# A change to a kernel

A Trainium2 kernel in raw Bass. Each change is traced through the code before it is run; then its result is given, and at the end why.

## The inputs

From the reference program:

~~~python
kernel_name = 'mk_decoder_preln_d1_seqx_r4_d61a82'
~~~

The reference program's inputs, by name, type and shape:

~~~text
x: float32 [8, 100, 256]
ctx_768: float32 [8, 361, 192]
L0_attn_a_logit: float32 [256]
L0_attn_W_dx: float32 [272, 256]
L0_attn_b_dx: float32 [256]
L0_attn_W_x: float32 [272, 256]
L0_attn_b_x: float32 [256]
L0_attn_W_gx: float32 [256, 256]
L0_attn_b_gx: float32 [256]
L0_attn_W_ga: float32 [256, 256]
L0_attn_b_ga: float32 [256]
L0_attn_W_o: float32 [256, 256]
L0_attn_b_o: float32 [256]
L0_xattn_Wq: float32 [256, 256]
L0_xattn_bq: float32 [256]
L0_xattn_Wk: float32 [192, 256]
L0_xattn_bk: float32 [256]
L0_xattn_Wv: float32 [192, 256]
L0_xattn_bv: float32 [256]
L0_xattn_Wo: float32 [256, 256]
L0_xattn_bo: float32 [256]
L0_ffn_Wg: float32 [256, 8]
L0_ffn_bg: float32 [8]
L0_ffn_W1: float32 [8, 256, 1024]
L0_ffn_b1: float32 [8, 1024]
L0_ffn_W2: float32 [8, 1024, 256]
L0_ffn_b2: float32 [8, 256]
~~~

## The kernel

This version passes the check below. Parts that the changes do not touch are left out, as marked.

~~~python
from contextlib import ExitStack
import concourse.bass as bass
import numpy as np
from concourse import mybir
F32 = mybir.dt.float32
F32R = mybir.dt.float32r
BF16 = mybir.dt.bfloat16
U32 = mybir.dt.uint32
ALU = mybir.AluOpType
ACT = mybir.ActivationFunctionType
AX = mybir.AxisListType
B, S, D = 8, 100, 256
C, DC = 361, 192
E, F, TOPK = 8, 1024, 2
PE_DIM = 16
CAP = -(-12 * B * S * TOPK // (10 * E))
HD = 32
EPS = 1e-5
P = 128
KD, KF = D // P, F // P
T = B * S
NG, GB = 2, B // 2
GT = GB * S
NC = 3
CR = -(-C // NC)
CP = NC * CR
CE = C + 1
DA = DC + 1
DB = DA - P
HR = CAP // 2
NH = 2 * E
KB = TOPK * B
OUT_ROWS = T + CAP
NQ = 5
RAW = 4
SCALE = 1.0 / float(np.sqrt(HD))
C_ID = 0
C_LM = C_ID + P
C_ONE = C_LM + S
C_MASK = C_ONE + P
C_EXP = C_MASK + P
C_TOKH = C_EXP + P
C_TOKL = C_TOKH + KB
C_ROW = C_TOKL + KB
C_SPARE = C_ROW + HR
C_ALL = C_SPARE + NH
V_LOGIT, V_BGX, V_BGA, V_BQ, V_BV, V_B1 = 0, 2, 4, 6, 8, 10
V_ALL = V_B1 + E * KF
R_PE, R_WX, R_WDX, R_BO = 0, S, S + D, S + 2 * D
R_ALL = S + 3 * D
L_X, L_DX, L_GX, L_GA, L_O = range(5)
A_WQ, A_WK, A_WV, A_WO = 0, D, D + DA, D + DA + DC
A_ALL = A_WO + D
def layer_kernel(nc, x, consts, vectors, rows, w_lru, w_att, y_turned, y_rows, wg, bg, w1, w2, b2,
                 xn_dram, out):
    with ExitStack() as ctx, ExitStack() as front:
        def sb(name, shape, dt=F32, where=ctx):
            return where.enter_context(nc.sbuf_tensor(name, shape, dt))
        def sem(name):
            return ctx.enter_context(nc.semaphore(name))
        bank = [ctx.enter_context(nc.psum_tensor(f"bank{i}", [P, 512], F32)) for i in range(8)]
        cst = sb("cst", [P, C_ALL])
        vec = sb("vec", [P, V_ALL])
        x_sb = sb("x_sb", [S, B, D])
        xn_sb = sb("xn_sb", [S, B, D])
# ... lines 66 to 72 left out
        bg_sb = sb("bg_sb", [S, E])
        raw = [sb(f"raw{i}", [P, KF * D]) for i in range(RAW)]
        w1_hi, w1_lo, w2_hi, w2_lo = ([None, None] for _ in range(4))
        def split_slot(i):
            w1_hi[i] = sb(f"w1_hi{i}", [P, KD, F], F32R)
            w1_lo[i] = sb(f"w1_lo{i}", [P, KD, F], F32R)
            w2_hi[i] = sb(f"w2_hi{i}", [P, KF, D], F32R)
            w2_lo[i] = sb(f"w2_lo{i}", [P, KF, D], F32R)
        split_slot(0)
        def fb(name, shape, dt=F32):
            return sb(name, shape, dt, front)
# ... lines 84 to 97 left out
        ga = fb("ga", [P, 2, T])
        rt = fb("rt", [P, 2, T])
        bvb = fb("bvb", [P, KD, S])
        m_sb = fb("m_sb", [P, KD, DA])
        qb = fb("qb", [P, 2])
        qbs = fb("qbs", [P, 2])
        wvo = fb("wvo", [P, 2, D])
        brow = fb("brow", [S, D])
        qT = fb("qT", [P, 2, T])
        probs = fb("probs", [S, 2, CP])
        pT = fb("pT", [CR, 2, NC * S])
        zT = fb("zT", [P, 2, 2, S])
        nmax = fb("nmax", [S, B])
        psums = fb("psums", [S, B])
        rsum = fb("rsum", [S, B])
        front.close()
        split_slot(1)
        lg = sb("lg", [S, B, E])
        top = sb("top", [S, B, 8])
        topi = sb("topi", [S, B, 8], U32)
        dlog = sb("dlog", [S, B])
        e2 = sb("e2", [S, B])
        den = sb("den", [S, B])
        gate = sb("gate", [S, KB])
        chosen = sb("chosen", [S, KB])
        hot = sb("hot", [S, E, KB], BF16)
        cum = sb("cum", [S, E * KB])
        pos = sb("pos", [S, E * KB])
        kept = sb("kept", [S, E, KB], BF16)
        posk = sb("posk", [S, E, KB])
        own = sb("own", [S, KB])
        low = sb("low", [S, KB], BF16)
        ishi = sb("ishi", [S, KB], BF16)
        hoth = sb("hoth", [S, E, 2, KB], BF16)
        tokq = sb("tokq", [S, NQ, KB], BF16)
        rhs = sb("rhs", [S, NQ, NH, KB], BF16)
        hotl = sb("hotl", [S, HR, KB], BF16)
        rows_b = sb("rows_b", [S, HR, KB], BF16)
        lm_b = sb("lm_b", [S, S], BF16)
        one_b = sb("one_b", [S, S], BF16)
        slot_gate = sb("slot_gate", [HR, NH])
        slot_tok = sb("slot_tok", [HR, NH])
        put_idx = sb("put_idx", [HR, NH], U32)
        get_idx = sb("get_idx", [HR, NH], U32)
        xe = sb("xe", [HR, 2, 2, D])
        xeT_hi = [sb(f"xeT_hi{i}", [P, KD, CAP], F32R) for i in range(2)]
        xeT_lo = [sb(f"xeT_lo{i}", [P, KD, CAP], F32R) for i in range(2)]
        hid = sb("hid", [P, KF, CAP])
        hid_hi = [sb(f"hid_hi{i}", [P, KF, CAP], F32R) for i in range(2)]
        hid_lo = [sb(f"hid_lo{i}", [P, KF, CAP], F32R) for i in range(2)]
        y_sb = sb("y_sb", [HR, 2, 2, D])
        ident = cst[:, C_ID:C_ID + P]
        ones = cst[:, C_ONE:C_ONE + P]
        ld_x = [sem(f"ld_x{g}") for g in range(NG)]
        ld_small, ld_rows, ld_lru, ld_att, ld_yT, ld_yr, ld_moe = (
            sem(n) for n in ("ld_small", "ld_rows", "ld_lru", "ld_att", "ld_yT", "ld_yr", "ld_moe"))
        ld_raw = [sem(f"ld_raw{i}") for i in range(RAW)]
        st_xn, st_out = sem("st_xn"), sem("st_out")
        v_chain, a_chain, p_chain = sem("v_chain"), sem("a_chain"), sem("p_chain")
        var_ready, rstd_ready, xn_ready = sem("var_ready"), sem("rstd_ready"), sem("xn_ready")
        nlog_ready, elog_ready, ae_ready, sin_ready = (
            sem(n) for n in ("nlog_ready", "elog_ready", "ae_ready", "sin_ready"))
        pe_tabs, tabs_ready, xt_ready = sem("pe_tabs"), sem("tabs_ready"), sem("xt_ready")
        bvb_ready = sem("bvb_ready")
        pe_turn, turn0_ready, turn1_ready = sem("pe_turn"), sem("turn0_ready"), sem("turn1_ready")
        pe_xh, xh_ready = sem("pe_xh"), sem("xh_ready")
        pe_setup, setup_ready = sem("pe_setup"), sem("setup_ready")
        pe_gate, gate_ready, sq_ready, rt_ready = (
            sem(n) for n in ("pe_gate", "gate_ready", "sq_ready", "rt_ready"))
        gxh_ready, h_ready = sem("gxh_ready"), sem("h_ready")
        pe_x2, x2_ready, xb_ready = sem("pe_x2"), sem("x2_ready"), sem("xb_ready")
        pe_q, q0_ready, q1_ready = sem("pe_q"), sem("q0_ready"), sem("q1_ready")
        pad_ready = sem("pad_ready")
        pe_score, nmax_ready, probs_ready = sem("pe_score"), sem("nmax_ready"), sem("probs_ready")
        pe_pT, pT_ready, pe_z, z_ready = sem("pe_pT"), sem("pT_ready"), sem("pe_z"), sem("z_ready")
        pe_x3, x3_ready = sem("pe_x3"), sem("x3_ready")
        pe_turn3, turn3_ready, pe_logits, lg_ready = (
            sem(n) for n in ("pe_turn3", "turn3_ready", "pe_logits", "lg_ready"))
        dlog_ready, e2_ready = sem("dlog_ready"), sem("e2_ready")
        hot_ready, pe_count, map_ready, pe_map = (
            sem(n) for n in ("hot_ready", "pe_count", "map_ready", "pe_map"))
        idx_ready = sem("idx_ready")
        w_hi, w_lo = sem("w_hi"), sem("w_lo")
        got = [sem(f"got{i}") for i in range(2)]
        put = sem("put")
        pe_xeT, xe_hi, xe_lo = sem("pe_xeT"), sem("xe_hi"), sem("xe_lo")
        pe_hid, hid_ready, hid_hi_ready, hid_lo_ready = (
            sem(n) for n in ("pe_hid", "hid_ready", "hid_hi_ready", "hid_lo_ready"))
        pe_y, y_ready = sem("pe_y"), sem("y_ready")
        block = ctx.enter_context(nc.Block())
        def tok(g):
            return slice(g * GT, (g + 1) * GT)
        def row_tok(b):
            return slice(b * S, (b + 1) * S)
        def raw_load(eng, u):
            if u >= RAW:
                eng.wait_ge(w_hi, u - RAW + 1)
                eng.wait_ge(w_lo, u - RAW + 1)
            src = (w1 if u % 2 == 0 else w2)[u // 2]
            eng.dma_start(raw[u % RAW][:, :], src).then_inc(ld_raw[u % RAW], 16)
        def split_of(u):
            hi, lo = ((w1_hi, w1_lo), (w2_hi, w2_lo))[u % 2]
            s = (u // 2) % 2
            flat = "p a b -> p (a b)"
            return hi[s][:, :, :].rearrange(flat), lo[s][:, :, :].rearrange(flat)
# ... lines 203 to 234 left out
        def _(pool):
            links = [0]
            def link(ins):
                links[0] += 1
                ins.then_inc(p_chain, 1)
                pool.wait_ge(p_chain, links[0])
            def rstd_of(layer, b):
                pool.wait_ge(var_ready, B * layer + b + 1)
                link(pool.tensor_scalar(veps[:, b:b + 1], mv[:, b, 1:2], EPS, None, ALU.add))
                pool.tensor_tensor(rstd[:, b:b + 1], veps[:, b:b + 1], pw[0:S, 0:1], ALU.pow).then_inc(rstd_ready, 1)
            link(pool.memset(pw[:, :], -0.5))
            link(pool.memset(half[:, :], 0.5))
            pool.wait_ge(ld_small, 32)
            pool.tensor_scalar(nlog[:, :], vec[:, V_LOGIT:V_LOGIT + 2], -1.0, 80.0,
                               ALU.mult, ALU.min).then_inc(nlog_ready, 1)
            for b in range(GB + 2):
# ... lines 251 to 281 left out
                rstd_of(2, b)
            def gather(e):
                if e >= 2:
                    pool.wait_ge(pe_xeT, e - 1)
                for j in range(2):
                    h = 2 * e + j
                    pool.indirect_dma_start(
                        xe[:, e % 2, j, :], None, xn_dram,
                        bass.IndirectOffsetOnAxis(ap=get_idx[:, h:h + 1], axis=0),
                        bounds_check=T - 1, oob_is_err=False).then_inc(got[e % 2], 16)
            def scatter_add(e):
                pool.wait_ge(put, 32 * e) if e else pool.wait_ge(st_out, 48)
                for j in range(2):
                    h = 2 * e + j
                    pool.wait_ge(y_ready, h + 1)
                    pool.indirect_dma_start(
                        out, bass.IndirectOffsetOnAxis(ap=put_idx[:, h:h + 1], axis=0),
                        y_sb[:, e % 2, j, :], None,
                        bounds_check=OUT_ROWS - 1, oob_is_err=True,
                        compute_op=ALU.add).then_inc(put, 16)
            pool.wait_ge(idx_ready, 2)
            pool.wait_ge(st_xn, 32)
            gather(0)
            gather(1)
            gather(2)
            for e in range(E):
                if e + 3 < E:
                    gather(e + 3)
                scatter_add(e)
            pool.wait_ge(put, 32 * E)
        @block.scalar
        def _(act):
            links = [0]
            def link(ins):
                links[0] += 1
                ins.then_inc(a_chain, 1)
                act.wait_ge(a_chain, links[0])
            def turn_evac(n, src):
                act.wait_ge(pe_turn, 2 * n + 2)
                act.activation(xnT[:, 1, tok(n % 2)], src[:, 0:GT], ACT.Copy).then_inc(turn1_ready, 1)
            def turn_pair_evac(p):
                act.wait_ge(pe_turn3, p + 1)
                act.activation(xnT[:, :, 2 * p * S:2 * (p + 1) * S],
                               bank[2 + p % 2][:, 0:2 * KD * S].rearrange("p (k t) -> p k t", k=KD),
                               ACT.Copy).then_inc(turn3_ready, 1)
            def w_high(u):
                act.wait_ge(ld_raw[u % RAW], 16 * (u // RAW + 1))
                if u >= 4:
                    act.wait_ge(pe_hid if u % 2 == 0 else pe_y,
                                (4 if u % 2 == 0 else 2) * (u // 2 - 1))
                act.activation(split_of(u)[0], raw[u % RAW][:, :], ACT.Copy).then_inc(w_hi, 1)
            act.dma_start(rows_sb[:, :], rows).then_inc(ld_rows, 16)
            act.dma_start(vec[:, :], vectors).then_inc(ld_small, 16)
            act.dma_start(wl[:, 0:L_GX, :, :], w_lru[:, 0:L_GX, :, :]).then_inc(ld_lru, 16)
            act.wait_ge(nlog_ready, 1)
            act.activation(nlog[:, :], nlog[:, :], ACT.Exp).then_inc(elog_ready, 1)
            turn_evac(0, bank[1])
            turn_evac(1, bank[1])
            act.wait_ge(pe_setup, 1)
            act.activation(m_sb[:, :, :], bank[6][:, 0:KD * DA], ACT.Copy)
            act.activation(qb[:, 0:1], bank[6][:, 400:401], ACT.Copy)
            act.activation(qb[0:DB, 1:2], bank[6][0:DB, 401:402], ACT.Copy)
            act.activation(qbs[:, 0:1], bank[6][:, 400:401], ACT.Copy, scale=SCALE)
            act.activation(qbs[0:DB, 1:2], bank[6][0:DB, 401:402], ACT.Copy, scale=SCALE).then_inc(setup_ready, 1)
            act.wait_ge(pe_setup, 2)
            act.activation(wvo[:, 0, :], bank[7][:, 0:D], ACT.Copy).then_inc(setup_ready, 1)
            act.activation(wvo[0:DC - P, 1, :], bank[7][0:DC - P, D:2 * D], ACT.Copy).then_inc(setup_ready, 1)
            act.wait_ge(pe_setup, 3)
            act.activation(brow[:, :], bank[0][0:S, 0:D], ACT.Copy).then_inc(setup_ready, 2)
            for g in range(NG):
                for m in range(2):
                    j = 4 * g + 2 * m
                    act.wait_ge(pe_gate, j + 1)
                    act.activation(ga[:, m, tok(g)], bank[j % 4][:, 0:GT], ACT.Sigmoid,
                                   bias=vec[:, V_BGA + m:V_BGA + m + 1]).then_inc(gate_ready, 1)
                    act.wait_ge(pe_gate, j + 2)
                    act.activation(gx[:, m, tok(g)], bank[(j + 1) % 4][:, 0:GT], ACT.Sigmoid,
                                   bias=vec[:, V_BGX + m:V_BGX + m + 1]).then_inc(gate_ready, 1)
                    act.wait_ge(gate_ready, j + 1)
                    act.activation(rt[:, m, tok(g)], ga[:, m, tok(g)], ACT.Square,
                                   scale=ae[:, m:m + 1]).then_inc(sq_ready, 1)
            for n in range(4):
                act.wait_ge(sq_ready, n + 1)
                act.activation(rt[:, n % 2, tok(n // 2)], rt[:, n % 2, tok(n // 2)], ACT.Sqrt,
                               bias=1.0, scale=-1.0).then_inc(rt_ready, 1)
            w_high(0)
            w_high(1)
            def q_evac(g):
                turn_evac(2 + g, bank[1])
                act.wait_ge(pe_q, 2 * g + 2)
                act.activation(qT[0:DB, 1, tok(g)], bank[3][0:DB, 0:GT], ACT.Identity,
                               bias=qbs[0:DB, 1:2], scale=SCALE).then_inc(q1_ready, 1)
            q_evac(0)
            act.wait_ge(pad_ready, 1)
            for b in range(B):
                act.wait_ge(nmax_ready, b + 1)
                if b >= 2:
                    act.wait_ge(pe_pT, b - 1)
                act.activation(probs[:, b % 2, 0:C], bank[4 + b % 2][0:S, 0:C], ACT.Exp,
                               bias=nmax[:, b:b + 1], accum_out=psums[:, b:b + 1]).then_inc(probs_ready, 1)
                act.wait_ge(pe_pT, b + 1)
                if b >= 2:
                    act.wait_ge(pe_z, b - 1)
                act.activation(pT[:, b % 2, :], bank[6][0:CR, 0:NC * S], ACT.Copy).then_inc(pT_ready, 1)
                act.wait_ge(pe_z, b + 1)
                if b >= 2:
                    act.wait_ge(pe_x3, b - 1)
                act.activation(zT[:, b % 2, 0, :], bank[7][:, 0:S], ACT.Copy)
                act.activation(zT[0:DC - P, b % 2, 1, :], bank[7][0:DC - P, S:2 * S],
                               ACT.Copy).then_inc(z_ready, 1)
                if b == 0:
                    q_evac(1)
                if b >= 4 and b % 2 == 0:
                    turn_pair_evac(b // 2 - 2)
            turn_pair_evac(2)
            turn_pair_evac(3)
            act.wait_ge(dlog_ready, 1)
            act.activation(e2[:, :], dlog[:, :], ACT.Exp).then_inc(e2_ready, 1)
            act.wait_ge(pe_logits, 4)
            w_high(2)
            def xe_high(e):
                act.wait_ge(pe_xeT, e + 1)
                if e >= 2:
                    act.wait_ge(pe_hid, 4 * (e - 1))
                act.activation(xeT_hi[e % 2][:, :, :], bank[6 + e % 2][:, 0:KD * CAP],
                               ACT.Copy).then_inc(xe_hi, 1)
            def hidden(e):
                for f in range(KF):
                    act.wait_ge(pe_hid, 4 * e + f // 2 + 1)
                    if e >= 1:
                        act.wait_ge(hid_lo_ready, 2 * (e - 1) + f // 4 + 1)
                    act.activation(hid[:, f, :], bank[f // 2][:, (f % 2) * CAP:(f % 2 + 1) * CAP],
                                   ACT.Gelu_apprx_tanh,
                                   bias=vec[:, V_B1 + e * KF + f:V_B1 + e * KF + f + 1]).then_inc(hid_ready, 1)
                    if f % 4 == 3:
                        act.wait_ge(hid_ready, KF * e + f + 1)
                        if e >= 2:
                            act.wait_ge(pe_y, 2 * (e - 1))
                        act.activation(hid_hi[e % 2][:, f - 3:f + 1, :], hid[:, f - 3:f + 1, :],
                                       ACT.Copy).then_inc(hid_hi_ready, 1)
            xe_high(0)
            xe_high(1)
            hidden(0)
            for e in range(E):
                if e + 2 < E:
                    xe_high(e + 2)
                if e + 1 < E:
                    w_high(2 * (e + 1) + 1)
                if e + 2 < E:
                    w_high(2 * (e + 2))
                if e + 1 < E:
                    hidden(e + 1)
        @block.tensor
        def _(pe):
            def turn(n, banks):
                g = n % 2
                for b in range(GB):
                    pe.wait_ge(xn_ready, B * (n // 2) + g * GB + b + 1)
                    for k in range(KD):
                        mm = pe.transpose(banks[k][:, row_tok(b)], xn_sb[:, g * GB + b, k * P:(k + 1) * P],
                                          ident[0:S, 0:S])
                        if b == GB - 1:
                            mm.then_inc(pe_turn, 1)
            def lru_mm(dst, w, m, rhs_of):
                for k in range(KD):
                    mm = pe.matmul(dst, wl[:, w, k, m * P:(m + 1) * P], rhs_of(k), start=k == 0, stop=k == KD - 1)
                return mm
            pe.wait_ge(ld_rows, 16)
            for m in range(2):
                pe.matmul(bank[7][:, m * S:(m + 1) * S], rows_sb[0:PE_DIM + 1, R_WX + m * P:R_WX + (m + 1) * P],
                          rows_sb[0:PE_DIM + 1, R_PE:R_PE + S], start=True, stop=True)
            pe.matmul(bank[7][0:S, D:2 * D], rows_sb[:, R_PE:R_PE + S], rows_sb[:, R_WDX:R_WDX + D],
                      start=True, stop=True).then_inc(pe_tabs, 1)
            pe.wait_ge(ld_small, 32)
            turn(0, bank[0:2])
            pe.wait_ge(ld_lru, 32)
            def xh_products(g):
                pe.wait_ge(turn0_ready, g + 1)
                pe.wait_ge(turn1_ready, g + 1)
                for m in range(2):
                    lru_mm(bank[2 + 2 * g + m][:, 0:GT], L_X, m, lambda k: xnT[:, k, tok(g)]).then_inc(pe_xh, 1)
            xh_products(0)
            turn(1, bank[0:2])
            xh_products(1)
            pe.wait_ge(ld_att, 16)
            for m in range(KD):
                for k in range(KD):
                    pe.matmul(bank[6][:, m * DA:(m + 1) * DA], wa[:, k, A_WQ + m * P:A_WQ + (m + 1) * P],
                              wa[:, k, A_WK:A_WK + DA], start=k == 0, stop=k == KD - 1)
            for m, n in ((0, P), (1, DB)):
                for k in range(KD):
                    mm = pe.matmul(bank[6][0:n, 400 + m:401 + m], wa[:, k, A_WK + m * P:A_WK + m * P + n],
                                   vec[:, V_BQ + k:V_BQ + k + 1], start=k == 0, stop=k == KD - 1)
            mm.then_inc(pe_setup, 1)
            pe.wait_ge(tabs_ready, 3)
# ... lines 477 to 482 left out
            for k in range(KD):
                pe.matmul(bank[0][0:S, 0:D], bvb[:, k, :], wa[:, k, A_WO:A_WO + D], start=k == 0, stop=False)
            pe.matmul(bank[0][0:S, 0:D], ones[0:1, 0:S], rows_sb[0:1, R_BO:R_BO + D],
                      start=False, stop=True).then_inc(pe_setup, 1)
            def gate_products(g):
                pe.wait_ge(xh_ready, 2 * g + 2)
                for i, (w, m) in enumerate(((L_GA, 0), (L_GX, 0), (L_GA, 1), (L_GX, 1))):
                    j = 4 * g + i
                    if j == 0:
                        pe.wait_ge(setup_ready, 5)
                    if j >= 4:
                        pe.wait_ge(gate_ready, j - 3)
                    lru_mm(bank[i][:, 0:GT], w, m, lambda k: xh[:, k, tok(g)]).then_inc(pe_gate, 1)
            def dx_products(pair):
                for i in range(2):
                    for k in range(KD):
                        pe.matmul(bank[4 + pair][0:S, i * D:(i + 1) * D], xnT[:, k, row_tok(2 * pair + i)],
                                  wl[:, L_DX, k, :], start=(i == 0 and k == 0), stop=False,
                                  skip_group_check=True)
            def h_products(pair):
                pe.wait_ge(h_ready, 2 * (pair // 2) + 2)
                for i in range(2):
                    for k in range(KD):
                        mm = pe.matmul(bank[4 + pair][0:S, i * D:(i + 1) * D], xh[:, k, row_tok(2 * pair + i)],
                                       wl[:, L_O, k, :], start=False, stop=(i == 1 and k == KD - 1),
                                       skip_group_check=True)
                mm.then_inc(pe_x2, 1)
# ... lines 510 to 516 left out
            def q_products(g):
                pe.wait_ge(turn0_ready, 3 + g)
                pe.wait_ge(turn1_ready, 3 + g)
                if g == 1:
                    pe.wait_ge(q0_ready, 1)
                    pe.wait_ge(q1_ready, 1)
                for m, n in ((0, P), (1, DB)):
                    for k in range(KD):
                        mm = pe.matmul(bank[2 + m][0:n, 0:GT], m_sb[:, k, m * P:m * P + n], xnT[:, k, tok(g)],
                                       start=k == 0, stop=k == KD - 1)
                    mm.then_inc(pe_q, 1)
            def scores(b):
                if b >= 2:
                    pe.wait_ge(probs_ready, b - 1)
                else:
                    pe.wait_ge(x2_ready, 4)
                pe.wait_ge(q0_ready, b // GB + 1)
                pe.wait_ge(q1_ready, b // GB + 1)
                for m, n in ((0, P), (1, DB)):
                    mm = pe.matmul(bank[4 + b % 2][0:S, 0:CE], qT[0:n, m, row_tok(b)],
                                   yT[0:n, m, b * CE:(b + 1) * CE], start=m == 0, stop=m == 1)
                mm.then_inc(pe_score, 1)
            def turn_probs(b):
                pe.wait_ge(probs_ready, b + 1)
                if b >= 1:
                    pe.wait_ge(pT_ready, b)
                for c in range(NC):
                    mm = pe.transpose(bank[6][0:CR, c * S:(c + 1) * S], probs[:, b % 2, c * CR:(c + 1) * CR],
                                      ident[0:S, 0:S])
                mm.then_inc(pe_pT, 1)
            def mix(b):
                pe.wait_ge(pT_ready, b + 1)
                if b >= 1:
                    pe.wait_ge(z_ready, b)
                for m, n in ((0, P), (1, DC - P)):
                    for c in range(NC):
                        mm = pe.matmul(bank[7][0:n, m * S:(m + 1) * S], yr[:, b * NC + c, m * P:m * P + n],
                                       pT[:, b % 2, c * S:(c + 1) * S], start=c == 0, stop=c == NC - 1)
                mm.then_inc(pe_z, 1)
            def project(b):
                pe.wait_ge(z_ready, b + 1)
                if b >= 2:
                    pe.wait_ge(x3_ready, b - 1)
                for m, n in ((0, P), (1, DC - P)):
                    mm = pe.matmul(bank[b % 2][0:S, 0:D], zT[0:n, b % 2, m, :], wvo[0:n, m, :],
                                   start=m == 0, stop=m == 1)
                mm.then_inc(pe_x3, 1)
# ... lines 564 to 576 left out
            def logits(p):
                pe.wait_ge(ld_moe, 48)
                pe.wait_ge(turn3_ready, p + 1)
                for i in range(2):
                    for k in range(KD):
                        c = 2 * KD * S + i * E
                        mm = pe.matmul(bank[2 + p % 2][0:S, c:c + E], xnT[:, k, row_tok(2 * p + i)], wg_sb[:, k, :],
                                       start=k == 0, stop=k == KD - 1)
                mm.then_inc(pe_logits, 1)
            pe.wait_ge(gate_ready, 8)
            turn(2, bank[0:2])
            q_products(0)
            pe.wait_ge(ld_yT, 16)
            scores(0)
            scores(1)
            pe.wait_ge(ld_yr, 16)
            for b in range(B):
                turn_probs(b)
                if b + 2 < B:
                    scores(b + 2)
                mix(b)
                if b == 0:
                    turn(3, bank[0:2])
                    q_products(1)
                if b >= 1:
                    project(b - 1)
                if b >= 4 and b % 2 == 0:
                    turn3(b // 2 - 2)
                if b >= 5 and b % 2 == 1:
                    logits((b - 5) // 2)
            project(B - 1)
            turn3(2)
            logits(2)
            turn3(3)
            logits(3)
            pe.wait_ge(hot_ready, 1)
            hots = hot[:, :, :].rearrange("p e k -> p (e k)")
            pe.matmul(bank[5][0:S, 0:P], lm_b[:, :], hots, start=True, stop=True)
            pe.matmul(bank[5][0:S, P:2 * P], one_b[:, :], hots, start=True, stop=True).then_inc(pe_count, 1)
            pe.wait_ge(map_ready, 1)
            for n in range(KB):
                mm = pe.matmul(bank[4][0:HR, 0:NQ * NH], hotl[:, :, n],
                               rhs[:, :, :, n].rearrange("p q h -> p (q h)"), start=n == 0, stop=n == KB - 1)
            mm.then_inc(pe_map, 1)
            def split_mm(dst, a, b, first, last):
                pe.matmul(dst, a[0], b[0], start=first, stop=False)
                pe.matmul(dst, a[0], b[1], start=False, stop=False)
                return pe.matmul(dst, a[1], b[0], start=False, stop=last)
            def turn_rows(e):
                pe.wait_ge(got[e % 2], 32 * (e // 2 + 1))
                if e >= 2:
                    pe.wait_ge(xe_lo, e - 1)
                for k in range(KD):
                    for j in range(2):
                        mm = pe.transpose(bank[6 + e % 2][:, k * CAP + j * HR:k * CAP + (j + 1) * HR],
                                          xe[:, e % 2, j, k * P:(k + 1) * P], ident[0:HR, 0:HR])
                mm.then_inc(pe_xeT, 1)
            def up(e):
                pe.wait_ge(xe_lo, e + 1)
                pe.wait_ge(w_lo, 2 * e + 1)
                s = e % 2
                for f in range(KF):
                    if e >= 1 and f % 2 == 0:
                        pe.wait_ge(hid_ready, KF * (e - 1) + f + 2)
                    for k in range(KD):
                        fs = slice(f * P, (f + 1) * P)
                        mm = split_mm(bank[f // 2][:, (f % 2) * CAP:(f % 2 + 1) * CAP],
                                      (w1_hi[s][:, k, fs], w1_lo[s][:, k, fs]),
                                      (xeT_hi[s][:, k, :], xeT_lo[s][:, k, :]), k == 0, k == KD - 1)
                    if f % 2 == 1:
                        mm.then_inc(pe_hid, 1)
            def down(e):
                pe.wait_ge(w_lo, 2 * e + 2)
                s = e % 2
                for j in range(2):
                    if e >= 1:
                        pe.wait_ge(y_ready, 2 * (e - 1) + j + 1)
                    hs = slice(j * HR, (j + 1) * HR)
                    for f in range(KF):
                        if j == 0 and f % 4 == 0:
                            pe.wait_ge(hid_lo_ready, 2 * e + f // 4 + 1)
                        mm = split_mm(bank[4 + j][0:HR, 0:D], (hid_hi[s][:, f, hs], hid_lo[s][:, f, hs]),
                                      (w2_hi[s][:, f, :], w2_lo[s][:, f, :]), f == 0, f == KF - 1)
                    mm.then_inc(pe_y, 1)
            turn_rows(0)
            turn_rows(1)
            up(0)
            for e in range(E):
                if e + 2 < E:
                    turn_rows(e + 2)
                if e + 1 < E:
                    up(e + 1)
                down(e)
        @block.vector
        def _(dve):
            links = [0]
            def link(ins):
                links[0] += 1
                ins.then_inc(v_chain, 1)
                dve.wait_ge(v_chain, links[0])
            def ln_stats(layer, b):
                link(dve.bn_stats(stats[:, b, :], x_sb[:, b, :]))
                dve.bn_aggr(mv[:, b, :], stats[:, b, :]).then_inc(var_ready, 1)
            def ln_scale(layer, b):
                dve.wait_ge(rstd_ready, B * layer + b + 1)
                dve.tensor_scalar(xn_sb[:, b, :], x_sb[:, b, :], mv[:, b, 0:1], rstd[:, b:b + 1],
                                  ALU.subtract, ALU.mult).then_inc(xn_ready, 1)
            def turn_evac(n, src):
                dve.wait_ge(pe_turn, 2 * n + 1)
                dve.tensor_copy(xnT[:, 0, tok(n % 2)], src[:, 0:GT]).then_inc(turn0_ready, 1)
            def w_low(u, parts=1, part=0):
                n = KF * D // parts
                cols = slice(part * n, (part + 1) * n)
                dve.wait_ge(w_hi, u + 1)
                hi, lo = split_of(u)
                ins = dve.tensor_tensor(lo[:, cols], raw[u % RAW][:, cols], hi[:, cols].bitcast(F32), ALU.subtract)
                if part == parts - 1:
                    ins.then_inc(w_lo, 1)
            for b in range(B + 1):
                if b % GB == 0 and b < B:
                    dve.wait_ge(ld_x[b // GB], 16)
                if b < B:
                    ln_stats(0, b)
                if b >= 1:
                    ln_scale(0, b - 1)
                if b == GB + 1:
                    dve.wait_ge(elog_ready, 1)
                    link(dve.tensor_scalar(nlog[:, :], nlog[:, :], 1.0, None, ALU.add))
                    dve.reciprocal(ae[:, :], nlog[:, :]).then_inc(ae_ready, 1)
                    turn_evac(0, bank[0])
            dve.wait_ge(pe_tabs, 1)
            dve.tensor_scalar(dxtab[:, :], bank[7][0:S, D:2 * D], 0.5, None, ALU.mult).then_inc(tabs_ready, 1)
            for k in range(KD):
                ins = dve.tensor_copy(bvb[:, k, :], vec[:, V_BV + k:V_BV + k + 1].to_broadcast([P, S]))
            ins.then_inc(bvb_ready, 1)
            dve.wait_ge(sin_ready, 1)
            for m in range(2):
                dve.tensor_scalar(xtab[:, m, :], bank[7][:, m * S:(m + 1) * S], s_in[:, m:m + 1], None,
                                  ALU.mult).then_inc(tabs_ready, 1)
            dve.wait_ge(tabs_ready, 3)
# ... lines 717 to 726 left out
            for g in range(NG):
                for m in range(2):
                    n = 2 * g + m
                    a = ga[:, m, tok(g)]
                    dve.wait_ge(sq_ready, n + 1)
                    link(dve.tensor_scalar(a, a, ae[:, m:m + 1], None, ALU.mult))
                    dve.memset(a[:, 0:GT:S], 0.0)
                    dve.wait_ge(gxh_ready, n + 1)
# ... lines 735 to 739 left out
            def x2_evac(pair):
                dve.wait_ge(pe_x2, pair + 1)
                dve.wait_ge(xt_ready, pair // 2 + 1)
                xp = x_sb[:, 2 * pair:2 * pair + 2, :].rearrange("p b d -> p (b d)")
                dve.scalar_tensor_tensor(xp, bank[4 + pair][0:S, :], 0.5, xp,
                                         ALU.mult, ALU.add).then_inc(x2_ready, 1)
                dve.wait_ge(x2_ready, pair + 1)
            def q_evac(g):
                dve.wait_ge(pe_q, 2 * g + 1)
                dve.wait_ge(setup_ready, 1)
                dve.tensor_scalar(qT[:, 0, tok(g)], bank[2][:, 0:GT], qb[:, 0:1], SCALE,
                                  ALU.add, ALU.mult).then_inc(q0_ready, 1)
            def row_max(b):
                dve.wait_ge(pe_score, b + 1)
                dve.tensor_reduce(nmax[:, b:b + 1], bank[4 + b % 2][0:S, 0:C], AX.X, ALU.max,
                                  negate=True).then_inc(nmax_ready, 1)
            def x3_evac(b):
                dve.wait_ge(pe_x3, b + 1)
                dve.wait_ge(xb_ready, b // GB + 1)
                link(dve.reciprocal(rsum[:, b:b + 1], psums[:, b:b + 1]))
                dve.scalar_tensor_tensor(x_sb[:, b, :], bank[b % 2][0:S, 0:D], rsum[:, b:b + 1], x_sb[:, b, :],
                                         ALU.mult, ALU.add).then_inc(x3_ready, 1)
                dve.wait_ge(x3_ready, b + 1)
                ln_stats(2, b)
            def best(p):
                pr = slice(2 * p, 2 * p + 2)
                dve.wait_ge(pe_logits, p + 1)
                c = 2 * KD * S
                dve.tensor_tensor(lg[:, pr, :], bank[2 + p % 2][0:S, c:c + 2 * E].rearrange("p (b e) -> p b e", e=E),
                                  bg_sb[:, :].unsqueeze(1).to_broadcast([S, 2, E]), ALU.add).then_inc(lg_ready, 1)
                dve.wait_ge(lg_ready, p + 1)
                dve.max(top[:, 2 * p, :], lg[:, 2 * p, :])
                link(dve.max(top[:, 2 * p + 1, :], lg[:, 2 * p + 1, :]))
                for b in (2 * p, 2 * p + 1):
                    dve.max_index(topi[:, b, :], top[:, b, :], lg[:, b, :])
# ... lines 775 to 798 left out
            for b in range(B):
# ... lines 800 to 807 left out
                if b >= 1:
                    x3_evac(b - 1)
                if b >= 6 and b % 2 == 0:
                    best(b // 2 - 3)
            ln_scale(2, B - 2)
# ... lines 813 to 819 left out
            dve.tensor_copy(rows_b[:, :, :], cst[0:S, C_ROW:C_ROW + HR].unsqueeze(2).to_broadcast([S, HR, KB]))
            best(3)
            dve.tensor_tensor(dlog[:, :], top[:, :, 1], top[:, :, 0], ALU.subtract).then_inc(dlog_ready, 1)
            dve.wait_ge(dlog_ready, 1)
            link(dve.tensor_copy(chosen[:, :].rearrange("p (k b) -> p k b", k=TOPK),
                                 topi[:, :, 0:TOPK].rearrange("p b k -> p k b")))
            dve.tensor_tensor(hot[:, :, :], chosen[:, :].unsqueeze(1).to_broadcast([S, E, KB]),
                              cst[0:S, C_EXP:C_EXP + E * KB].rearrange("p (e k) -> p e k", e=E),
                              ALU.is_equal).then_inc(hot_ready, 1)
            dve.wait_ge(e2_ready, 1)
            link(dve.tensor_scalar(den[:, :], e2[:, :], 1.0, None, ALU.add))
            link(dve.reciprocal(gate[:, 0:B], den[:, :]))
            link(dve.tensor_tensor(gate[:, B:2 * B], gate[:, 0:B], e2[:, :], ALU.mult))
            for n in range(3):
                link(dve.tensor_copy(tokq[:, 2 + n, :], gate[:, :]))
                if n < 2:
                    link(dve.tensor_tensor(gate[:, :], gate[:, :], tokq[:, 2 + n, :], ALU.subtract))
            dve.wait_ge(pe_count, 1)
            link(dve.tensor_tensor_scan(cum[:, :], cst[0:S, C_MASK:C_MASK + E * KB], bank[5][0:S, P:2 * P], 0.0,
                                        ALU.mult, ALU.add))
            link(dve.tensor_tensor(pos[:, :], bank[5][0:S, 0:P], cum[:, :], ALU.add))
            flat = "p e k -> p (e k)"
            dve.scalar_tensor_tensor(kept[:, :, :].rearrange(flat), pos[:, :], float(CAP),
                                     hot[:, :, :].rearrange(flat), ALU.is_lt, ALU.mult)
            link(dve.tensor_tensor(posk[:, :, :].rearrange(flat), pos[:, :], hot[:, :, :].rearrange(flat), ALU.mult))
            link(dve.tensor_reduce(own[:, :], posk[:, :, :].rearrange("p e k -> p k e"), AX.X, ALU.add))
            dve.tensor_tensor(tokq[:, 1, :], cst[0:S, C_TOKL:C_TOKL + KB], own[:, :], ALU.subtract)
            link(dve.tensor_scalar(ishi[:, :], own[:, :], float(HR), None, ALU.is_ge))
            link(dve.scalar_tensor_tensor(low[:, :], ishi[:, :], -float(HR), own[:, :], ALU.mult, ALU.add))
            dve.tensor_tensor(hotl[:, :, :], low[:, :].unsqueeze(1).to_broadcast([S, HR, KB]), rows_b[:, :, :],
                              ALU.is_equal)
            link(dve.tensor_tensor(hoth[:, :, 1, :], kept[:, :, :], ishi[:, :].unsqueeze(1).to_broadcast([S, E, KB]),
                                   ALU.mult))
            link(dve.tensor_tensor(hoth[:, :, 0, :], kept[:, :, :], hoth[:, :, 1, :], ALU.subtract))
            dve.tensor_tensor(rhs[:, :, :, :],
                              hoth[:, :, :, :].rearrange("p e j k -> p (e j) k").unsqueeze(1).to_broadcast([S, NQ, NH, KB]),
                              tokq[:, :, :].unsqueeze(2).to_broadcast([S, NQ, NH, KB]),
                              ALU.mult).then_inc(map_ready, 1)
            dve.wait_ge(pe_map, 1)
            qcol = [bank[4][0:HR, q * NH:(q + 1) * NH] for q in range(NQ)]
            link(dve.tensor_tensor(slot_tok[:, :], qcol[0], cst[0:HR, C_SPARE:C_SPARE + NH], ALU.add))
            link(dve.tensor_tensor(slot_tok[:, :], qcol[1], slot_tok[:, :], ALU.add))
            dve.tensor_scalar(get_idx[:, :], slot_tok[:, :], float(T - 1), None, ALU.min).then_inc(idx_ready, 1)
            dve.tensor_copy(put_idx[:, :], slot_tok[:, :]).then_inc(idx_ready, 1)
            link(dve.tensor_copy(slot_gate[:, :], qcol[2]))
            link(dve.tensor_tensor(slot_gate[:, :], qcol[3], slot_gate[:, :], ALU.add))
            dve.tensor_tensor(slot_gate[:, :], qcol[4], slot_gate[:, :], ALU.add)
            def xe_low(e):
                dve.wait_ge(xe_hi, e + 1)
                dve.tensor_tensor(xeT_lo[e % 2][:, :, :], bank[6 + e % 2][:, 0:KD * CAP].rearrange(
                    "p (k r) -> p k r", k=KD), xeT_hi[e % 2][:, :, :].bitcast(F32), ALU.subtract).then_inc(xe_lo, 1)
            def hidden_low(e):
                for n in range(2):
                    fs = slice(4 * n, 4 * n + 4)
                    dve.wait_ge(hid_hi_ready, 2 * e + n + 1)
                    dve.tensor_tensor(hid_lo[e % 2][:, fs, :], hid[:, fs, :], hid_hi[e % 2][:, fs, :].bitcast(F32),
                                      ALU.subtract).then_inc(hid_lo_ready, 1)
            def y_rows_out(e):
                for j in range(2):
                    h = 2 * e + j
                    dve.wait_ge(pe_y, h + 1)
                    if e >= 2 and j == 0:
                        dve.wait_ge(put, 32 * (e - 1))
                    yo = y_sb[:, e % 2, j, :]
                    link(dve.tensor_tensor(yo, bank[4 + j][0:HR, 0:D], b2_sb[:, e, :], ALU.add))
                    dve.tensor_scalar(yo, yo, slot_gate[:, h:h + 1], None, ALU.mult).then_inc(y_ready, 1)
            w_low(2)
            xe_low(0)
            xe_low(1)
            hidden_low(0)
            for e in range(E):
                if e + 2 < E:
                    xe_low(e + 2)
                if e + 1 < E:
                    w_low(2 * (e + 1) + 1)
                if e + 2 < E:
                    w_low(2 * (e + 2))
                if e + 1 < E:
                    hidden_low(e + 1)
                y_rows_out(e)
def position_features():
    at = np.arange(S, dtype=np.float32)[:, None]
    div = np.exp(np.arange(0, PE_DIM, 2, dtype=np.float32) * np.float32(-np.log(10000.0) / PE_DIM))
    pe = np.zeros((S, PE_DIM), np.float32)
    pe[:, 0::2] = np.sin(at * div)
    pe[:, 1::2] = np.cos(at * div)
    return (pe / np.float32(10) / np.float32(10)).T
def constants():
    c = np.zeros((P, C_ALL), np.float32)
    row = np.arange(P)
    c[:, C_ID:C_ID + P] = np.eye(P)
    c[:, C_LM:C_LM + S] = (row[:, None] < np.arange(S)[None]) - 1.0
    c[:, C_ONE:C_ONE + P] = 1.0
    c[:, C_MASK:C_MASK + P] = np.arange(P) % KB != 0
    c[:, C_EXP:C_EXP + P] = np.arange(P) // KB
    token = (np.arange(KB) % B)[None] * S + row[:, None] - T
    c[:, C_TOKH:C_TOKH + KB] = token // 4 * 4
    c[:, C_TOKL:C_TOKL + KB] = token % 4
    c[:, C_ROW:C_ROW + HR] = np.arange(HR)
    c[:, C_SPARE:C_SPARE + NH] = T + row[:, None] + HR * (np.arange(NH) % 2)[None]
    return c
def kernel(**inputs):
    import numpy as _np
    import concourse.bacc as _bacc
    from concourse import mybir as _mybir
    from concourse.bass_utils import run_bass_kernel_spmd as _run
    v = {k: _np.asarray(a) for k, a in inputs.items()}
    def blocks(w):
        return w.reshape(-1, P, w.shape[-1]).transpose(1, 0, 2)
    def cols(w):
        return w.reshape(-1, P).T
    cat, f32 = _np.concatenate, _np.float32
    w_x, w_dx = v["L0_attn_W_x"], v["L0_attn_W_dx"]
    ctx = v["ctx_768"]
    rows = _np.zeros((PE_DIM + 2, R_ALL), f32)
    rows[:, R_PE:R_PE + S] = cat([position_features(), _np.ones((2, S), f32)])
    rows[:PE_DIM, R_WX:R_WX + D] = w_x[D:]
    rows[PE_DIM, R_WX:R_WX + D] = v["L0_attn_b_x"]
    rows[:PE_DIM, R_WDX:R_WDX + D] = w_dx[D:]
    rows[PE_DIM, R_WDX:R_WDX + D] = v["L0_attn_b_dx"]
    rows[PE_DIM + 1, R_WDX:R_WDX + D] = v["L0_attn_b_o"]
# ... lines 941 to 946 left out
    arrays = {
# ... lines 948 to 952 left out
        "w_lru": _np.stack([blocks(w) for w in (w_x[:D], w_dx[:D], v["L0_attn_W_gx"], v["L0_attn_W_ga"],
                                                v["L0_attn_W_o"])], 1),
        "w_att": cat([blocks(v["L0_xattn_Wq"].T), blocks(v["L0_xattn_Wk"].T), blocks(v["L0_xattn_bk"][:, None]),
                      blocks(v["L0_xattn_Wv"].T), blocks(v["L0_xattn_Wo"])], 2),
        "y_turned": y_turned.reshape(2, P, B * CE).transpose(1, 0, 2),
        "y_rows": y_rows.reshape(B * NC, CR, DC).transpose(1, 0, 2),
        "wg": blocks(v["L0_ffn_Wg"]),
        "bg": v["L0_ffn_bg"][None],
        "w1": v["L0_ffn_W1"].reshape(E, KD, P, F).transpose(0, 2, 1, 3).reshape(E, P, KD * F),
        "w2": v["L0_ffn_W2"].reshape(E, KF, P, D).transpose(0, 2, 1, 3).reshape(E, P, KF * D),
        "b2": v["L0_ffn_b2"],
    }
    arrays = {f"in_{k}_dram": _np.ascontiguousarray(a) for k, a in arrays.items()}
    nc = _bacc.Bacc("TRN2", target_bir_lowering=False, num_devices=1)
    args = [nc.dram_tensor(n, a.shape, _mybir.dt.from_np(a.dtype), kind="ExternalInput").ap()
            for n, a in arrays.items()]
    xn_dram = nc.dram_tensor("xn_dram", (T, D), _mybir.dt.float32, kind="Internal").ap()
    out = nc.dram_tensor("out_0_dram", (OUT_ROWS, D), _mybir.dt.float32, kind="ExternalOutput").ap()
# ... lines 971 to 974 left out
~~~

## The check

Each version is built for the chip and then run in the instruction-level simulator with its race detector on. The run must end, and the outputs must be finite and agree with the reference within bounds. A version can fail by a data race, a semaphore race, a deadlock, NaN or inf, wrong values, a read of memory that it has not written, or a refusal by the build. The simulator fills memory that was never written with NaN and refuses most reads of bytes that still belong to an earlier tile. The race detector takes semaphore waits and drains, with what follows from them, as order. Queue order serves between TensorE's matmuls and transposes, except in the row-tile case below; on another engine it does not order a compute instruction's write after an earlier compute instruction's read, whatever the distance. It also counts as data races, when nothing orders them, two engines on one PSUM bank and 32-partition quadrant, reads included; two matmuls from different row tiles of one tiling mode into one bank and quadrant; and two Pool instructions in which different Q7 cores both read or both write the same 16 partitions, the cores being counted from each operand's start partition. A wait on an engine's compute instruction covers its earlier compute instructions. Most reads of SBUF or PSUM bytes last written under another tensor's name are refused, padding included.

## Change 1, to the kernel above

~~~diff
--- before.py
+++ after.py
@@ -146,6 +146,7 @@
         hid_hi = [sb(f"hid_hi{i}", [P, KF, CAP], F32R) for i in range(2)]
         hid_lo = [sb(f"hid_lo{i}", [P, KF, CAP], F32R) for i in range(2)]
         y_sb = sb("y_sb", [HR, 2, 2, D])
+        warm = sb("warm", [P, 4])
         ident = cst[:, C_ID:C_ID + P]
         ones = cst[:, C_ONE:C_ONE + P]
         ld_x = [sem(f"ld_x{g}") for g in range(NG)]
@@ -330,11 +331,14 @@
                     act.wait_ge(pe_hid if u % 2 == 0 else pe_y,
                                 (4 if u % 2 == 0 else 2) * (u // 2 - 1))
                 act.activation(split_of(u)[0], raw[u % RAW][:, :], ACT.Copy).then_inc(w_hi, 1)
+            def load_table(i, func):
+                act.activation(warm[:, i:i + 1], ones[:, 0:1], func)
             act.dma_start(rows_sb[:, :], rows).then_inc(ld_rows, 16)
             act.dma_start(vec[:, :], vectors).then_inc(ld_small, 16)
             act.dma_start(wl[:, 0:L_GX, :, :], w_lru[:, 0:L_GX, :, :]).then_inc(ld_lru, 16)
             act.wait_ge(nlog_ready, 1)
             act.activation(nlog[:, :], nlog[:, :], ACT.Exp).then_inc(elog_ready, 1)
+            load_table(0, ACT.Sigmoid)
             turn_evac(0, bank[1])
             turn_evac(1, bank[1])
             act.wait_ge(pe_setup, 1)
@@ -364,6 +368,7 @@
                 act.wait_ge(sq_ready, n + 1)
                 act.activation(rt[:, n % 2, tok(n // 2)], rt[:, n % 2, tok(n // 2)], ACT.Sqrt,
                                bias=1.0, scale=-1.0).then_inc(rt_ready, 1)
+            load_table(1, ACT.Exp)
             w_high(0)
             w_high(1)
             def q_evac(g):
@@ -397,6 +402,7 @@
             turn_pair_evac(3)
             act.wait_ge(dlog_ready, 1)
             act.activation(e2[:, :], dlog[:, :], ACT.Exp).then_inc(e2_ready, 1)
+            load_table(2, ACT.Gelu_apprx_tanh)
             act.wait_ge(pe_logits, 4)
             w_high(2)
             def xe_high(e):
@@ -405,8 +411,10 @@
                     act.wait_ge(pe_hid, 4 * (e - 1))
                 act.activation(xeT_hi[e % 2][:, :, :], bank[6 + e % 2][:, 0:KD * CAP],
                                ACT.Copy).then_inc(xe_hi, 1)
-            def hidden(e):
+            def hidden(e, between=None):
                 for f in range(KF):
+                    if between is not None and f == KF // 2:
+                        xe_high(between)
                     act.wait_ge(pe_hid, 4 * e + f // 2 + 1)
                     if e >= 1:
                         act.wait_ge(hid_lo_ready, 2 * (e - 1) + f // 4 + 1)
@@ -420,8 +428,7 @@
                         act.activation(hid_hi[e % 2][:, f - 3:f + 1, :], hid[:, f - 3:f + 1, :],
                                        ACT.Copy).then_inc(hid_hi_ready, 1)
             xe_high(0)
-            xe_high(1)
-            hidden(0)
+            hidden(0, between=1)
             for e in range(E):
                 if e + 2 < E:
                     xe_high(e + 2)
@@ -631,11 +638,13 @@
                         mm = pe.transpose(bank[6 + e % 2][:, k * CAP + j * HR:k * CAP + (j + 1) * HR],
                                           xe[:, e % 2, j, k * P:(k + 1) * P], ident[0:HR, 0:HR])
                 mm.then_inc(pe_xeT, 1)
-            def up(e):
+            def up(e, between=None):
                 pe.wait_ge(xe_lo, e + 1)
                 pe.wait_ge(w_lo, 2 * e + 1)
                 s = e % 2
                 for f in range(KF):
+                    if between is not None and f == KF // 2:
+                        turn_rows(between)
                     if e >= 1 and f % 2 == 0:
                         pe.wait_ge(hid_ready, KF * (e - 1) + f + 2)
                     for k in range(KD):
@@ -659,8 +668,7 @@
                                       (w2_hi[s][:, f, :], w2_lo[s][:, f, :]), f == 0, f == KF - 1)
                     mm.then_inc(pe_y, 1)
             turn_rows(0)
-            turn_rows(1)
-            up(0)
+            up(0, between=1)
             for e in range(E):
                 if e + 2 < E:
                     turn_rows(e + 2)
@@ -868,8 +876,10 @@
                 dve.wait_ge(xe_hi, e + 1)
                 dve.tensor_tensor(xeT_lo[e % 2][:, :, :], bank[6 + e % 2][:, 0:KD * CAP].rearrange(
                     "p (k r) -> p k r", k=KD), xeT_hi[e % 2][:, :, :].bitcast(F32), ALU.subtract).then_inc(xe_lo, 1)
-            def hidden_low(e):
+            def hidden_low(e, between=None):
                 for n in range(2):
+                    if between is not None and n == 1:
+                        xe_low(between)
                     fs = slice(4 * n, 4 * n + 4)
                     dve.wait_ge(hid_hi_ready, 2 * e + n + 1)
                     dve.tensor_tensor(hid_lo[e % 2][:, fs, :], hid[:, fs, :], hid_hi[e % 2][:, fs, :].bitcast(F32),
@@ -885,8 +895,7 @@
                     dve.tensor_scalar(yo, yo, slot_gate[:, h:h + 1], None, ALU.mult).then_inc(y_ready, 1)
             w_low(2)
             xe_low(0)
-            xe_low(1)
-            hidden_low(0)
+            hidden_low(0, between=1)
             for e in range(E):
                 if e + 2 < E:
                     xe_low(e + 2)
~~~

### Trace

1. Hunks in diff order.
 - `warm = sb("warm", [P, 4])`: a new SBUF tensor of 16 bytes a partition, allocated after `front.close()` and after `y_sb`.
 - `load_table(i, func)` on ACT reads `ones[:, 0:1]` (in `cst`) and writes `warm[:, i:i+1]`, with no semaphore. It is called after the first Exp (Sigmoid), after the Sqrt loop (Exp) and after the `e2` Exp (Gelu).
 - ACT `hidden(e, between)`: `xe_high(1)` moves to just before f = 4 of `hidden(0)`.
 - PE `up(e, between)`: `turn_rows(1)` (bank 7, `pe_xeT`) moves to just before f = 4 of `up(0)`.
 - DVE `hidden_low(e, between)`: `xe_low(1)` (`xeT_lo[1]`, `xe_lo`) moves to just before n = 1 of `hidden_low(0)`.

2. Is `cst` written before `load_table(0, ...)` reads it? ACT has passed `act.wait_ge(nlog_ready, 1)`. Pool signals that after `pool.wait_ge(ld_small, 32)`. Two loads of 16 fill that count: `vec`, and one issued in an omitted part. PE relies on the same count before using `ident`, which is also in `cst`. The later calls follow on. Columns 0, 1 and 2 of `warm` differ and nothing reads them, and [128,1] fp32 SBUF operands are legal for ACT. Sigmoid, Exp and Gelu are already used in this kernel. On sets, the Trainium skill says that a switch costs a table load, which the compiler places.

3. Where does `warm` lie? It reuses `front` space, and its first two writes come while `front` data is live. Bytes from the start of `front` to `warm`:
 - `split_slot(1)` is 4 × 8192 = 32768.
 - `lg` to `own`, `low` and `ishi` bring it to 35936; `hoth`, `tokq` and `rhs` to 39168.
 - `hotl` and `rows_b` (HR = 120, 3840 each) bring it to 46848; `lm_b`, `one_b` and the four slot tensors to 47504.
 - `xe` 51600, `xeT` 59280, `hid` 66960, `hid_hi` 82320, `hid_lo` 97680, `y_sb` 101776.
 
 With 32-byte padding `warm` starts near 101824.

4. What front tensor is there? The declarations before `ga` are omitted. Uses imply `rows_sb` 3472, `wl` 10240, `wa` 7176, `yT` 23168, `yr` 18432, `xh` 6400, `gx` 6400, `xtab` 800, `dxtab` 1024 and small ones, about 77.3 KB if `xnT` is not among them. Then `ga` ends at 83.7 KB, `rt` 90.1, `bvb` 90.9, `m_sb` 92.5, `wvo` 94.6, `brow` 95.6, `qT` 102.0 and `probs` 104.9. On that count `warm` falls in the last tokens of `qT[:, 1, ...]`, or at the start of `probs`. Shapes and order of the omitted lines are not printed, so this is an estimate. If `xnT` (6400) were in `front`, the spot would move into `brow`.

5. Does the estimated spot hurt? `qT[0:DB, 1, tok(1)]` is written by ACT in `q_evac(1)`, after both early `load_table` calls. The order is more than queue order: `q1_ready` from `q_evac(0)` covers `load_table(1)`, `scores(0)` waits on it, `row_max` follows `pe_score`, and ACT waits on `nmax_ready` before the first `probs` write, so also before `q_evac(1)` in trip b = 0. The bytes PE reads are thus last written as `qT`, or as `probs`. The third call follows `dlog_ready`, which lies behind `best(3)` and `pe_logits` 4, so behind all `scores` and `project`. No reader of those bytes remains.

6. Would `brow` hurt? `brow` is filled by ACT before the gates, and `load_table(1, ...)` comes after them with nothing ordering it against `brow`'s reader, which is in omitted lines. That would be a race or a refused read. It needs `xnT` inside `front`, which the printed lines do not settle. `act.wait_ge(pe_logits, 4)` before `w_high(2)` is compatible with either layout. This remains the main open risk.

7. Space: the base is near 100.3 KB and `front` near 109 KB, about 209.4 KB against about 212,800 bytes. The peak is the front phase, and `warm` ends below it at about 101.8 KB, so the peak does not grow on this estimate.

8. Can the moved blocks wait in a ring? By hand for e = 0:
 - PE: `turn_rows(0)` gives `pe_xeT` 1. `up(0)` waits for `xe_lo` 1 and `w_lo` 1, runs f = 0..3, and reaches `pe_hid` 2. Then `turn_rows(1)` waits for `got[1]` 32 only and gives `pe_xeT` 2. Then f = 4..7 gives `pe_hid` 4.
 - ACT: `xe_high(0)`; f = 0..3 wait for `pe_hid` 1, 1, 2, 2; `hid_hi_ready` 1; then `xe_high(1)` waits for `pe_xeT` 2, met by PE without anything more from ACT; f = 4..7 wait for 3 and 4.
 - DVE: `xe_low(0)`, n = 0 on `hid_hi_ready` 1, then `xe_low(1)` on `xe_hi` 2, then n = 1 on `hid_hi_ready` 2.
 - Pool: `gather(1)` has no wait; `gather(2)` needs `pe_xeT` 1; `gather(3)` needs 2.
 
 Every wait looks back in this order, so no cycle forms.

9. Counts afterwards: `pe_xeT` is 2 and `xe_hi` and `xe_lo` are 2 before the e loop, as earlier. `turn_rows(2)` waits for `got[0]` 64 and `xe_lo` 1. `turn_rows(3)` waits for `xe_lo` 2, which covers the read of bank 7 by `xe_low(1)`. `up(1)` waits for `xe_lo` 2 and `w_lo` 3. Middle and last trips pass `between=None` and are unchanged. Each of these semaphores has one incrementing engine.

10. Bank conflicts: during f = 4..7 PE writes banks 2 and 3, and the moved transposes write bank 7. ACT reads bank 7 after `pe_xeT` 2, and DVE reads it after `xe_hi` 2, so ACT and DVE do not meet there. The Trainium skill's PSUM page makes two engines on one bank and quadrant an error even for reads; `xe_hi` keeps that apart. Bank 7's earlier reader, the `zT` copies, is behind `z_ready`. The transposes open and close no accumulation in banks 0 to 3: each f group closes before f = 4.

11. `hidden(0)` at f = 3 still issues `hid_hi` after `hid_ready` 4, and `xe_high(1)` touches neither `hid` nor its slots. `xe[1]` is read by the moved transposes before `gather(3)`, which waits for `pe_xeT` 2.

12. Weighing: the reordering closes on all engines. The riskiest new access is `load_table(1, ...)` writing `warm` over front space; on the estimated layout the waits on `q1_ready`, `pe_score` and `nmax_ready` close it. A different omitted layout could give a race or a refused read. The forecast is a pass with moderate confidence.

Verdict before the run: it passes the check (chance of passing: 64 in 100).

### Result

The version passed the check.

## Why change 1 passed

A near version produced NaN or inf:

~~~text
NonfiniteError: dt.float32@vec_set:[[74, 128], [1, 1]]_acted has 57 nonfinite elements, 44.53125%
~~~

From that version to this one:

~~~diff
--- before.py
+++ after.py
@@ -333,5 +333,5 @@
                 act.activation(split_of(u)[0], raw[u % RAW][:, :], ACT.Copy).then_inc(w_hi, 1)
             def load_table(i, func):
-                act.activation(warm[:, i:i + 1], vec[:, 0:1], func)
+                act.activation(warm[:, i:i + 1], ones[:, 0:1], func)
             act.dma_start(rows_sb[:, :], rows).then_inc(ld_rows, 16)
             act.dma_start(vec[:, :], vectors).then_inc(ld_small, 16)
~~~

The change broke most easily in the operand that `load_table` feeds to the activation. It never uses the result, but the checker requires finite values on the way too. In the passing version the operand is `ones[:, 0:1]`, and `constants()` sets `c[:, C_ONE:C_ONE + P] = 1.0`. Sigmoid, Exp and Gelu of 1 are all finite. `nlog_ready` lies behind `pool.wait_ge(ld_small, 32)`, so the table has landed by the count on which PE's use of `ident` relies.

The near version read `vec[:, 0:1]`, the logit column (`V_LOGIT` is 0). The message's pattern `[[74, 128], [1, 1]]` fits it: `V_ALL` is 10 + 64 = 74 elements per row, 128 partitions, one column. Of its 128 results 57 were nonfinite. The message does not name the function. Likely it is the Exp call, `load_table(1, ACT.Exp)`, overflowing fp32 on large positive logits. The real path has a guard: Pool computes `-1.0` times the logit and applies `ALU.min` with 80.0 before ACT's Exp. The unguarded warm-up had none.

The deciding rule comes from the check, with the message: a nonfinite result of an activation fails, even in an unread buffer. The moved transposes and splits keep their `got`, `pe_xeT` and `xe_hi` waits, and `up(1)` still waits for `xe_lo` 2.

On a chip. No chip run of this version is shown, and a pass in the simulator leaves that open.

The trace in hindsight. The forecast was right. Steps 8 to 10 decided the reordering: `pe_hid` 2, `pe_xeT` 2 and `xe_hi` 2 recount correctly, with no cycle and no bank 7 conflict. The gap is in step 2, which tested arrival and legality of the operand but not whether the three functions stay finite on it; step 12 then placed the largest risk in where `warm` lies. Steps 3 and 4 recount, to 101824 bytes for `warm` and about 77.1 KB for the tensors that step 4 sizes before `ga` (77.3 with its small ones), but steps 4 to 7 rest on left-out declarations. The pass settles for the checker that the placement of `warm` gives no race or refused read and that the space suffices. Whether the layout that ran is step 4's or step 6's with `brow` is not printed.

To carry over. When a change adds an activation only to load a table, check that the function stays finite on every value of its dummy operand, because this checker also rejects nonfinite values in an activation's result that nothing reads.
